# A change to a kernel

A Trainium2 kernel in raw Bass. Each change is traced through the code before it is run; then its result is given, and at the end why.

## The kernel

This version passes the check below. Parts that the changes do not touch are left out, as marked.

~~~python
from contextlib import ExitStack, contextmanager
import concourse.bass as bass
from concourse import mybir
import numpy as np
ALU = mybir.AluOpType
ACT = mybir.ActivationFunctionType
F32 = mybir.dt.float32
F32R = mybir.dt.float32r
BF16 = mybir.dt.bfloat16
I32 = mybir.dt.int32
U32 = mybir.dt.uint32
AX_X = mybir.AxisListType.X
P = 128
B = 4
S = 512
Q = S // P
NT = B * Q
T = B * S
# ... lines 19 to 27 left out
        self.sem = sem
        self.base = 0
# ... lines 30 to 36 left out
def signal(core, name):
    if name not in core.signals:
        core.signals[name] = Signal(core.ctx.enter_context(core.nc.semaphore(name)))
    return core.signals[name]
def stage_ends(core, **totals):
    for name, total in totals.items():
        core.signals[name].base += total
def three_passes(pe, out, w_hi, w_lo, a_hi, a_lo, start=True):
    pe.matmul(out, w_hi, a_hi, start=start, stop=False, skip_group_check=True)
    pe.matmul(out, w_hi, a_lo, start=False, stop=False, skip_group_check=True)
    return pe.matmul(out, w_lo, a_hi, start=False, stop=True, skip_group_check=True)
def setup(core, x, ct, wmod):
    nc = core.nc
    sb = lambda name, shape, dt=F32: core.ctx.enter_context(nc.sbuf_tensor(name, shape, dt))
    core.x = sb("x_tok", [P, NT, P])
    core.h = sb("h_feat", [P, T])
    core.ident = sb("ident", [P, P])
    core.ident_bf = sb("ident_bf", [P, P], BF16)
    core.mask = sb("causal_mask", [P, P], BF16)
    core.gate_f = sb("gate_feat", [P, 2, LAYERS, B])
    core.own_tile = sb("own_tile", [P, S])
    core.ones = sb("ones", [P, P])
    core.ones_r = sb("ones_r", [P, P], F32R)
    core.shift = sb("shift", [P, LAYERS, 2, B])
    core.scale = sb("scale", [P, LAYERS, 2, B])
    core.gate = sb("gate", [P, LAYERS, 2, B, P])
    core.g_rows = nc.dram_tensor("g_rows", [17, T], F32).ap()
    core.zeros = sb("zeros", [P, 1024])
    core.slots_in = nc.dram_tensor("slots_in", [L3_SLOTS, P], F32).ap()
    core.slots_out = nc.dram_tensor("slots_out", [L3_SLOTS, P], F32).ap()
# ... lines 67 to 69 left out
    (loaded, consts, silu_c, mod_psum, mod_free, gate_step, gate_psum, by_act, by_dve) = (signal(core, n) for n in (
        "loaded", "consts", "silu_c", "mod_psum", "mod_free", "gate_step", "gate_psum", "gate_by_act", "gate_by_dve"))
    rows = [(l, k) for l in range(LAYERS) for k in range(2)]
    with ExitStack() as ctx:
        tmp = lambda name, shape, dt=F32: ctx.enter_context(nc.sbuf_tensor(name, shape, dt))
# ... lines 75 to 81 left out
        with nc.Block() as block:
            @block.sync
            def _(sp):
# ... lines 85 to 88 left out
                for k in range(ZERO_FILLS):
                    part = L3_SLOTS // ZERO_FILLS
                    sp.dma_start(core.slots_in[k * part:(k + 1) * part, :].rearrange("(p r) d -> p (r d)", p=P),
                                 core.zeros[:]).then_inc(zeroed.sem, 16)
                sp.wait_ge(*x_loaded(16))
            @block.gpsimd
            def _(pool):
                pool.memset(core.zeros[:], 0.0).then_inc(consts.sem, 1)
# ... lines 97 to 102 left out
                pool.affine_select(out=core.own_tile[:], in_=core.own_tile[:], compare_op=ALU.not_equal, fill=1.0,
                                   base=0, pattern=[[-1, Q], [0, P]], channel_multiplier=1).then_inc(consts.sem, 1)
                for m in (core.ident, core.ident_bf):
                    pool.affine_select(out=m[:], in_=m[:], compare_op=ALU.not_equal, fill=1.0, base=0,
                                       pattern=[[-1, P]], channel_multiplier=1).then_inc(consts.sem, 1)
                pool.affine_select(out=core.mask[:], in_=core.mask[:], compare_op=ALU.is_ge, fill=NEG, base=0,
                                   pattern=[[-1, P]], channel_multiplier=1).then_inc(consts.sem, 1)
            @block.scalar
            def _(act):
                act.wait_ge(*loaded(32))
                act.activation(sc[:], c_sb[:], ACT.Silu).then_inc(silu_c.sem, 1)
                for n, (l, k) in enumerate(rows):
                    if n % 2:
                        act.wait_ge(*gate_psum(n + 1))
                        act.copy(core.gate[:, l, k], gate_ps[:, n % 4]).then_inc(by_act.sem, 1)
# ... lines 118 to 136 left out
            def _(dve):
# ... lines 138 to 148 left out
                for half in range(2):
                    dve.tensor_copy(core.shift[:, :, half, :], mod_ps[:, 2 + 2 * half]).then_inc(mod_free.sem, 1)
# ... lines 151 to 156 left out
    stage_ends(core, loaded=32, x_loaded=16, consts=CONSTS, silu_c=1, mod_psum=1, mod_free=4, gate_step=4,
               gate_psum=2 * LAYERS, gate_by_act=LAYERS, gate_by_dve=LAYERS)
def layer_norm(core, layer, half):
# ... lines 160 to 163 left out
    with ExitStack() as ctx:
        tmp = lambda name, shape, dt=F32: ctx.enter_context(nc.sbuf_tensor(f"{name}_{layer}{half}", shape, dt))
# ... lines 166 to 176 left out
        with nc.Block() as block:
# ... lines 178 to 210 left out
            def _(act):
# ... lines 212 to 220 left out
                def modulate(b):
                    act.wait_ge(*tr(b + 1))
                    act.activation(core.h[:, b * S:(b + 1) * S], ps[:, b % 2, :], ACT.Identity,
                                   bias=core.shift[:, layer, half, b:b + 1],
                                   scale=core.scale[:, layer, half, b:b + 1]).then_inc(done.sem, 1)
# ... lines 226 to 243 left out
    stage_ends(core, ln_stats=B, ln_aggr=B, ln_var=B, ln_std=B, ln_rstd=B, ln_shift=B, ln_normed_dve=B,
# ... lines 245 to 247 left out
def values(core, name, source, w, bias, width):
    nc = core.nc
    loaded, vps, va, vd, v_ones = (signal(core, n) for n in ("loaded", "v_psum", "v_by_act", "v_by_dve", "v_ones"))
    w_cleared = signal(core, "w_cleared")
# ... lines 252 to 257 left out
    with ExitStack() as ctx:
        w_sb = ctx.enter_context(nc.sbuf_tensor(f"wv_{name}", [P, width], F32))
# ... lines 260 to 305 left out
    stage_ends(core, loaded=16 if bias is None else 32, v_psum=len(jobs), v_by_act=len(jobs) // 2,
             v_by_dve=len(jobs) // 2, v_ones=2,
             w_cleared=0 if bias is None else 1)
def values_by_parts(core, name, w, width):
    nc = core.nc
    loaded, vps, va, vd, w_high, w_split, h_high, h_split = (signal(core, n) for n in (
# ... lines 312 to 314 left out
    with ExitStack() as ctx:
        tmp = lambda n, dt=F32: ctx.enter_context(nc.sbuf_tensor(f"{n}_{name}", [P, width], dt))
        w_sb, w_hi, w_lo = tmp("wv"), tmp("wv_high", F32R), tmp("wv_low", F32R)
# ... lines 318 to 321 left out
        with nc.Block() as block:
# ... lines 323 to 326 left out
            def _(pe):
                for n, (t, c) in enumerate(jobs):
                    if t == 0:
                        pe.wait_ge(*w_split(c + 1))
# ... lines 331 to 335 left out
                    three_passes(pe, ps[:, n % 4, :], core.h_hi[:, at], core.h_lo[:, at], w_hi[:, columns(c)],
                                 w_lo[:, columns(c)]).then_inc(vps.sem, 1)
            @block.scalar
            def _(act):
                def high(b):
                    act.copy(core.h_hi[:, tokens(b)], core.h[:, tokens(b)]).then_inc(h_high.sem, 1)
                high(0)
                act.wait_ge(*loaded(16))
                for c in range(width // C):
                    act.copy(w_hi[:, columns(c)], w_sb[:, columns(c)]).then_inc(w_high.sem, 1)
                for n, (t, c) in enumerate(jobs):
                    if t % Q == 0 and c == 0 and t // Q + 1 < B:
                        high(t // Q + 1)
                    if n % 2:
                        act.wait_ge(*vps(n + 1))
                        act.copy(v[:, t, columns(c)], bank(n)).then_inc(va.sem, 1)
            @block.vector
            def _(dve):
# ... lines 354 to 358 left out
                for c in range(width // C):
                    dve.wait_ge(*w_high(c + 1))
                    dve.tensor_tensor(w_lo[:, columns(c)], w_sb[:, columns(c)], w_hi[:, columns(c)].bitcast(F32),
                                      ALU.subtract).then_inc(w_split.sem, 1)
                for n, (t, c) in enumerate(jobs):
                    if t % Q == 0 and c == 0 and t // Q + 1 < B:
                        low(t // Q + 1)
                    if n % 2 == 0:
                        dve.wait_ge(*vps(n + 1))
                        dve.tensor_copy(v[:, t, columns(c)], bank(n)).then_inc(vd.sem, 1)
    stage_ends(core, loaded=16, v_psum=len(jobs), v_by_act=len(jobs) // 2, v_by_dve=len(jobs) // 2,
               w1_high=width // C, w1_split=width // C, h_high=B, h_split=B)
def wide_attention(core, layer, causal, wq, wk, wo, bo):
# ... lines 372 to 391 stand in the diff
        k_a, k_b = tmp("k_parts_a", [P, 4, S], F32R), tmp("k_parts_b", [P, 4, S], F32R)
        pt = tmp("probs_t", [P, 4, Q, S])
# ... lines 394 to 407 stand in the diff
        in_batch = lambda g: g % G
        keys = lambda i: (i + 1) * P if causal else S
        seen = lambda i: slice(i * P if causal else 0, S)
        half = lambda j: slice(j % 2 * 64, j % 2 * 64 + 64)
        other = lambda j: half(j + 1)
        max_rows = lambda j: slice(other(j).start, other(j).start + Q)
        turned = s_ps[0:Q, 1, 0:P]
        with nc.Block() as block:
# ... lines 416 to 443 stand in the diff
                    pool.wait_ge(*probs((j + 1) * Q))
                    pool.tensor_tensor(tick[:], core.zeros[:, 0:1], core.zeros[:, 0:1], ALU.add)
                    for i in range(Q):
                        own = pt[:, j % 4, i, i * P:(i + 1) * P]
                        last = pool.affine_select(out=own, in_=own, compare_op=ALU.is_ge, fill=0.0, base=0,
                                                  pattern=[[1, P]], channel_multiplier=-1)
                    last.then_inc(masked.sem, 1)
                    pool.wait_ge(*masked(j + 1))
                def sum_keys(j):
                    a, out = pt[:, j % 4], key_sums(j)
                    if j >= 4:
                        pool.wait_ge(*z_full(j // 2 - 1))
                    n = j * (Z_STEPS - 1)
                    if causal:
                        pool.tensor_copy(out[:, 0:P], a[:, 0, 0:P]).then_inc(z_step.sem, 1)
                        n += 1
                    else:
                        pool.wait_ge(*probs(j * Q + 2))
                    pool.tensor_tensor(out[:, seen(1)], a[:, 0, seen(1)], a[:, 1, seen(1)], ALU.add).then_inc(z_step.sem, 1)
                    for c in range(2, Q):
                        n += 1
                        pool.wait_ge(*z_step(n))
                        if not causal:
                            pool.wait_ge(*probs(j * Q + c + 1))
                        last = pool.tensor_tensor(out[:, seen(c)], out[:, seen(c)], a[:, c, seen(c)], ALU.add)\
# ... lines 469 to 487 stand in the diff
                    if b:
                        pool.wait_ge(*x_biased(b))
                    pool.tensor_tensor(bog[:], bo_sb[:], core.gate[:, layer, 0, b, :], ALU.mult).then_inc(bo_gated.sem, 1)
                    pool.wait_ge(*bo_gated(b + 1))
                    xb = core.x[:, Q * b:Q * b + Q, :]
                    pool.tensor_tensor(xb, xb, bog[:].unsqueeze(1).broadcast_to([P, Q, P]), ALU.add)\
                        .then_inc(x_biased.sem, 1)
                for j in range(NJ + 1):
# ... lines 496 to 502 left out
            def _(pe):
                def project(g, m, made):
                    s, tokens = g % 2, slice(batch(g) * S, batch(g) * S + S)
                    if m == 0:
                        pe.wait_ge(*w_split(g + 1))
                    if made is not None:
                        pe.wait_ge(*made)
                    three_passes(pe, qk_ps[:], w_hi[:, s, m, :], w_lo[:, s, m, :], core.h_hi[:, tokens],
                                 core.h_lo[:, tokens]).then_inc((k_full if m else q_full).sem, 1)
                def scores(j, i):
# ... lines 513 to 515 left out
                    if i == 1 and j:
                        pe.wait_ge(*max_placed(j))
                    if j or i >= 2:
                        pe.wait_ge(*neg_max(j * Q + i - 1))
                    mm = pe.matmul(s_ps[:, i % 2, 0:keys(i)], q_st[:, j % QR, i * P:(i + 1) * P], k_a[:, j % 4, 0:keys(i)],
                                   start=True, stop=True)
                    if causal:
                        mm = pe.matmul(s_ps[:, i % 2, i * P:(i + 1) * P], core.ident_bf[:], core.mask[:], start=False,
                                       stop=True, skip_group_check=True)
# ... lines 525 to 531 stand in the diff
                    into = p_ps[:, i % 2, seen(i)]
                    pe.matmul(into, k_a[:, j % 4, i * P:(i + 1) * P], q_st[:, j % QR, seen(i)], start=True, stop=False)
                    if i == 0:
                        pe.wait_ge(*k_made(j + 1))
                        pe.wait_ge(*max_placed(j + 1))
                    pe.matmul(into, k_b[:, j % 4, i * P:(i + 1) * P], q_b[:, j % QR, seen(i)], start=False, stop=True)\
                      .then_inc(probs_full.sem, 1)
                def times_v(g, c):
                    if c == 0:
                        pe.wait_ge(*ctx_made(g))
                    pe.wait_ge(*(masked(2 * g + 2) if causal else probs((2 * g + 1) * Q + c + 1)))
                    for h in range(2):
                        j = 2 * g + h
                        f = (in_batch(g) * 2 + h) * DV
                        mm = pe.matmul(o_ps[half(h), seen(c)], core.v[:, batch(g) * Q + c, f:f + DV], pt[:, j % 4, c, seen(c)],
                                       start=c == 0, stop=c == Q - 1, skip_group_check=True)
                    if c == Q - 1:
# ... lines 549 to 565 stand in the diff
                        pe.wait_ge(*y_gated(batch(g)))
                    for q in range(Q):
                        mm = pe.matmul(y_ps[:, q * P:(q + 1) * P], ctx_t[:, q * P:(q + 1) * P], wo_sb[:, in_batch(g), :],
                                       start=in_batch(g) == 0 and q == 0, stop=in_batch(g) == G - 1,
                                       skip_group_check=True)
                    mm.then_inc(y_full.sem, 1)
                def window(j):
                    g = (j - 3) // 2
                    has_v = j >= 3 and g < NG
                    chunk = 0 if j % 2 else 2
                    has_t = 1 <= j <= NJ
                    if j < NJ:
# ... lines 578 to 591 stand in the diff
                        scores(j, 2)
                    if has_v:
# ... lines 594 to 601 stand in the diff
                        scores_t(j - 1, 3)
                    if j % 2:
                        if j >= 5:
                            project_out((j - 5) // 2)
                        if (j + 3) // 2 < NG:
                            project((j + 3) // 2, 0, k_made(j + 3))
                    elif j // 2 + 1 < NG:
                        project(j // 2 + 1, 1, q_made(j + 4))
# ... lines 610 to 613 left out
                for j in range(NJ + 4):
                    window(j)
            @block.scalar
            def _(act):
                def high_of_q(j):
                    if j % 2 == 0:
                        act.wait_ge(*q_full(j // 2 + 1))
                    act.mul(q_b[half(j), j % QR, :], qk_ps[half(j), :], SCALE)
                    act.mul(q_st[half(j), j % QR, :], qk_ps[half(j), :], SCALE).then_inc(q_high.sem, 1)
                def high_of_k(j, rows):
                    if j % 2 == 0:
                        act.wait_ge(*k_full(j // 2 + 1))
                    return act.copy(k_a[rows(j), j % 4, :], qk_ps[half(j), :])
                def exps(j, i):
                    act.wait_ge(*probs_full(j * Q + i + 1))
                    if i == 0 and j >= 4:
# ... lines 630 to 642 stand in the diff
                        for h in (2 * t, 2 * t + 1):
                            if j % 2 == 0:
                                high_of_q(h)
                            else:
# ... lines 647 to 665 stand in the diff
                def low_of_q(j):
                    dve.wait_ge(*q_high(j + 1))
                    dve.scalar_tensor_tensor(q_st[other(j), j % QR, :], qk_ps[half(j), :], SCALE,
                                             q_st[half(j), j % QR, :].bitcast(F32), ALU.mult, ALU.subtract)\
                       .then_inc(q_made.sem, 1)
                def low_of_k(j):
                    dve.wait_ge(*k_high(j + 1))
                    dve.tensor_tensor(k_b[half(j), j % 4, :], qk_ps[half(j), :], k_a[half(j), j % 4, :].bitcast(F32),
                                      ALU.subtract).then_inc(k_made.sem, 1)
                def maxima(j, i):
                    dve.wait_ge(*s_full(j * Q + i + 1))
                    dve.tensor_reduce(nm[:, j % 2, i:i + 1], s_ps[:, i % 2, 0:keys(i)], AX_X, ALU.max, negate=True)\
                       .then_inc(neg_max.sem, 1)
                def place_max(j):
                    dve.wait_ge(*max_turned(j + 1))
                    tiles = lambda a: a.rearrange("p (t c) -> p t c", t=Q)
                    dve.tensor_tensor(tiles(q_b[max_rows(j), j % QR, :]), turned.unsqueeze(1).broadcast_to([Q, Q, P]),
# ... lines 683 to 691 stand in the diff
                    dve.tensor_tensor(ctx_t[:], o_ps[:], rzb, ALU.mult).then_inc(ctx_made.sem, 1)
                def add_to_x(b):
                    dve.wait_ge(*y_full(G * (b + 1)))
                    dve.wait_ge(*ctx_made(min(G * (b + 1) + 1, NG)))
                    dve.tensor_tensor(yg, y_ps[:].rearrange("p (q d) -> p q d", q=Q),
                                      core.gate[:, layer, 0, b, :].unsqueeze(1).broadcast_to([P, Q, P]), ALU.mult)\
                       .then_inc(y_gated.sem, 1)
                    dve.wait_ge(*y_gated(b + 1))
                    dve.wait_ge(*x_biased(b + 1))
                    xb = core.x[:, Q * b:Q * b + Q, :]
                    dve.tensor_tensor(xb, xb, yg, ALU.add).then_inc(x_added.sem, 1)
                def window(j):
                    t, g = j // 2 + 1, (j - 4) // 2
# ... lines 705 to 710 stand in the diff
                        if j < NJ:
# ... lines 712 to 719 stand in the diff
                for h in range(2):
                    low_of_q(h)
                for h in range(2):
                    low_of_k(h)
# ... lines 724 to 733 stand in the diff
    nc = core.nc
    hpg = HEADS // groups
    Q_STEP = 4
    hv = hpg * dv
    split8 = minus is not None
    KK = wk.shape[1]
    NG = B * groups
    (loaded, out_scaled, x_biased, q_full, k_full, q_plain, k_plain, q_high, k_high, q_made, k_made, s_full,
     neg_max, diag_made, probs_full, probs, o_full, sums_inverse, ctx_ready, ctx_t_full, ctx_turned, y_full, x_added,
     q_cleared) = (signal(core, n) for n in (
         "loaded", "out_scaled", "x_biased", "q_full", "k_full", "q_plain", "k_plain", "q_high", "k_high", "q_made",
         "k_made", "s_full", "neg_max", "diag_made", "probs_full", "probs", "o_full", "sums_inverse", "ctx_ready",
         "ctx_t_full", "ctx_turned", "y_full", "x_added", "q_cleared"))
    wslot = [signal(core, "weights_slot0"), signal(core, "weights_slot1")]
    loads = 16 * (5 if split8 else 2)
    rows_cleared = signal(core, "rows_cleared")
    masked, b_cleared, max_turned, max_placed = (signal(core, n) for n in (
        "masked", "b_cleared", "max_turned", "max_placed"))
    w_high, w_split = signal(core, "w_high"), signal(core, "w_split")
    clears = (KK < P) + 2 * (hv < P)
    with ExitStack() as ctx:
        tmp = lambda name, shape, dt=F32: ctx.enter_context(nc.sbuf_tensor(f"{name}_{layer}", shape, dt))
        psum = lambda name, shape: ctx.enter_context(nc.psum_tensor(f"{name}_{layer}", shape, F32))
        wq_s = tmp("wq_slot", [P, 2, P])
        wk_s = tmp("wk_slot", [P, 2, P])
        if not split8:
            w_hi, w_lo = tmp("w_high", [P, 2, 2, P], F32R), tmp("w_low", [P, 2, 2, P], F32R)
# ... lines 761 to 768 left out
        bog = tmp("bo_gated", [P, B, P])
# ... lines 770 to 778 left out
        nm = tmp("neg_max", [P, 2, Q])
# ... lines 780 to 788 left out
        batch = lambda g: g // groups
        in_batch = lambda g: g % groups
# ... lines 791 to 793 left out
        half = lambda h: slice(h % 2 * 64, h % 2 * 64 + 64)
        other = lambda h: half(h + 1)
# ... lines 796 to 799 left out
        with nc.Block() as block:
            @block.sync
            def _(sp):
                sp.dma_start(wo_sb[:], wo.rearrange("g f n -> f g n")).then_inc(loaded.sem, 16)
                sp.dma_start(bo_sb[:], bo.broadcast_to([P, P])).then_inc(loaded.sem, 16)
# ... lines 805 to 808 left out
                def load(g, s):
                    sp.dma_start(wq_s[:, s, :], wq[in_batch(g), :, :]).then_inc(wslot[s].sem, 16)
                    sp.dma_start(wk_s[0:KK, s, :], wk[in_batch(g), :, :]).then_inc(wslot[s].sem, 16)
                if KK < P:
                    sp.wait_ge(*rows_cleared(1))
                load(0, 0)
                load(1, 1)
                with sp.Fori(1, NG // 2) as i:
                    for s in range(2):
                        sp.wait_ge(*(k_full if split8 else w_split)(2 * (i - 1) + s + 1))
                        load(2 * i + s, s)
            @block.gpsimd
            def _(pool):
                def split(g, s):
                    pool.wait_ge(*wslot[s](32 * (g // 2) + 32))
                    if not (isinstance(g, int) and g < 2):
                        pool.wait_ge(*k_full(g - 2 + 1))
                    for m, w in enumerate((wq_s, wk_s)):
                        last = pool.tensor_tensor(w_hi[:, s, m, :], w[:, s, :], core.zeros[:, 0:P], ALU.add)
                    last.then_inc(w_high.sem, 1)
                    pool.wait_ge(*w_high(g + 1))
                    for m, w in enumerate((wq_s, wk_s)):
                        last = pool.tensor_tensor(w_lo[:, s, m, :], w[:, s, :], w_hi[:, s, m, :].bitcast(F32),
                                                  ALU.subtract)
                    last.then_inc(w_split.sem, 1)
# ... lines 834 to 842 left out
                if KK < P:
                    pool.memset(wk_s[:], 0.0).then_inc(rows_cleared.sem, 1)
# ... lines 845 to 850 left out
                for b in range(B):
                    pool.tensor_tensor(wog[0:hv, b], wo_sb[:],
                                       core.gate[0:hv, layer, 0, b, :].unsqueeze(1).broadcast_to([hv, groups, P]),
# ... lines 854 to 858 left out
                for b in range(B):
                    xb = core.x[:, Q * b:Q * b + Q, :]
                    pool.tensor_tensor(xb, xb, bog[:, b, :].unsqueeze(1).broadcast_to([P, Q, P]), ALU.add)\
                        .then_inc(x_biased.sem, 1)
                if causal or not split8:
                    def select(g, h, i):
                        n = (g * hpg + h) * Q + i
                        pool.wait_ge(*probs(n + 1))
# ... lines 867 to 869 left out
                        pool.affine_select(out=own, in_=own, compare_op=ALU.is_ge, fill=0.0, base=0, pattern=[[1, P]],
                                           channel_multiplier=-1).then_inc(masked.sem, 1)
# ... lines 872 to 884 left out
            def _(pe):
# ... lines 886 to 891 left out
                def project_q(g, s, turned):
                    pe.wait_ge(*(wslot[s](32 * (g // 2) + 32) if split8 else w_split(g + 1)))
                    if turned is not None:
                        pe.wait_ge(*turned)
                    project(turn_ps[:], 0, wq_s, core.h, g, s).then_inc(q_full.sem, 1)
                def project_k(g, s, added):
                    if added is not None:
                        pe.wait_ge(*added)
                    project(add_ps[:], 1, wk_s, k_source, g, s).then_inc(k_full.sem, 1)
                def scores(g, s, h, i):
# ... lines 902 to 905 left out
                    if not (among_first(g, h, 1) and i < 2):
                        pe.wait_ge(*neg_max(n - 1))
# ... lines 908 to 914 left out
                def scores_t(g, s, h, i):
                    j = g * hpg + h
                    if not (among_first(g, h, 1) and i < 2):
                        pe.wait_ge(*probs(j * Q + i - 1))
# ... lines 919 to 923 left out
                    if i == 0:
                        pe.wait_ge(*(diag_made((j + 1) * Q) if split8 else max_placed(j + 1)))
# ... lines 926 to 932 left out
                    mm.then_inc(probs_full.sem, 1)
                def turn_max(g, h):
                    pe.wait_ge(*neg_max((g * hpg + h + 1) * Q))
                    pe.matmul(turned_max(h), nm[:, h % 2, :], core.ident[:].rearrange("p (a c) -> p a c", a=Q),
                              start=True, stop=True).then_inc(max_turned.sem, 1)
                def times_v(g, h, i):
                    j = g * hpg + h
                    pe.wait_ge(*(masked(j * Q + i + 1) if causal else probs((j + 1) * Q)))
# ... lines 941 to 948 left out
                    if i == Q - 1:
                        mm.then_inc(o_full.sem, 1)
# ... lines 951 to 957 left out
                def project_out(g, left):
# ... lines 959 to 963 left out
                    mm.then_inc(y_full.sem, 1)
# ... lines 965 to 1021 left out
            def _(act):
                def high_of_q(g, s, h):
                    if h == 0:
                        act.wait_ge(*q_full(g + 1))
                    if split8 and h == 0:
                        act.activation(q_f[:], turn_ps[:], ACT.Identity, scale=q_scale,
                                       bias=qb_s[:, bass.ds(in_batch(g), 1)]).then_inc(q_plain.sem, 1)
# ... lines 1029 to 1045 left out
                def exps(g, h, i):
                    n = (g * hpg + h) * Q + i
                    act.wait_ge(*probs_full(n + 1))
                    act.activation(pt[:, h % 2, i, seen_by(i)], p_ps[:, i % 2, seen_by(i)], ACT.Exp)\
                        .then_inc(probs.sem, 1)
# ... lines 1051 to 1187 left out
    stage_ends(core, loaded=loads, weights_slot0=16 * NG, weights_slot1=16 * NG, out_scaled=2 * B, x_biased=B,
               q_full=NG, k_full=NG, q_plain=NG if split8 else 0, k_plain=NG if split8 else 0,
# ... lines 1190 to 1195 left out
               max_turned=0 if split8 else heads,
               max_placed=0 if split8 else heads,
               w_high=0 if split8 else NG, w_split=0 if split8 else NG)
def route(core, layer, E, gate_w, gate_b, kind, source=None, chosen=None, weights=None):
    nc = core.nc
    K = 3 if kind == "renormed" else 2
    loaded, full, step, to_exp, exped, iotas = (signal(core, n) for n in
                                                ("loaded", "logits_full", "dve_step", "to_exp", "exped", "iotas"))
    g_cleared = signal(core, "g_cleared")
    counts = {}
    with ExitStack() as ctx:
        tmp = lambda name, shape, dt=F32: ctx.enter_context(nc.sbuf_tensor(f"{name}_r{layer}", shape, dt))
# ... lines 1208 to 1225 left out
        with nc.Block() as block:
# ... lines 1227 to 1252 left out
            def _(dve):
# ... lines 1254 to 1259 left out
                exps = 0
# ... lines 1261 to 1338 left out
    stage_ends(core, loaded=16 if gate_b is None else 32, logits_full=1, dve_step=counts["step"], to_exp=counts["exps"],
             exped=counts["exps"], g_cleared=2 if chosen is None else 0, iotas=2 if kind == "renormed" else 1)
class ExpertWeights:
    def __init__(self, core, ctx, layer, w1, w2, mult=None):
        tmp = lambda name, shape, dt=F32: ctx.enter_context(core.nc.sbuf_tensor(f"{name}_e{layer}", shape, dt))
        self.w1, self.w2, self.mult, self.zeros = w1, w2, mult, core.zeros
# ... lines 1345 to 1354 left out
    def load(self, sp, e, s):
        sp.dma_start(self.w1_s[:, s, :], self.w1[e, :, :]).then_inc(self.slot[s].sem, 16)
        sp.dma_start(self.w2_s[:, s, :], self.w2[e, :, :]).then_inc(self.slot[s].sem, 16)
        if self.mult is not None:
            sp.dma_start(self.mu_s[:, s, :], self.mult[e, :, :]).then_inc(self.slot[s].sem, 16)
# ... lines 1360 to 1372 left out
def gate_rows(core, layer, E, b2):
    nc = core.nc
    loaded, turned, g_copied, g_stored = (signal(core, n) for n in ("loaded", "g_turned", "g_copied", "g_stored"))
# ... lines 1376 to 1398 left out
    stage_ends(core, loaded=0 if b2 is None else 16, g_turned=B, g_copied=B, g_stored=16)
def experts(core, layer, E, FR, FB, func, weights, b1=None, biased=True):
# ... lines 1401 to 1407 left out
        signal(core, n) for n in (
         "h_high", "h_split", "up_full", "activated", "product_made", "weighed", "a_high", "a_made", "down_done",
         "y_copied", "y_turned"))
# ... lines 1411 to 1415 left out
    with ExitStack() as ctx:
        tmp = lambda name, shape, dt=F32: ctx.enter_context(nc.sbuf_tensor(f"{name}_e{layer}", shape, dt))
# ... lines 1418 to 1437 left out
        with nc.Block() as block:
            @block.sync
            def _(sp):
# ... lines 1441 to 1444 left out
                def load_token_weights(e, s, k):
                    if old(e, 2):
                        sp.wait_ge(*weighed((e - 2) * U + (k + 1) * U // 2))
                    half = slice(k * T // 2, (k + 1) * T // 2)
# ... lines 1449 to 1616 left out
    stage_ends(core, h_high=B, h_split=B, up_full=units, activated=units, product_made=units if glu else 0,
               weighed=units, a_high=units, a_made=units, down_done=units, w1_high=E, w1_split=E,
               w2_scaled=E if weights.mult is not None else 0, w2_high=E, w2_split=E, y_copied=B, y_turned=B,
               weights_slot0=16 * loads * ((E + 1) // 2), weights_slot1=16 * loads * (E // 2),
# ... lines 1621 to 1625 left out
    loaded, full, gelu, lat = (signal(core, n) for n in ("loaded", "lat_psum", "lat_gelu", "lat_made"))
# ... lines 1627 to 1663 left out
    stage_ends(core, loaded=32, lat_psum=B, lat_gelu=B, lat_made=B, lat_rest_set=2)
def rms_norm(core, name, layer, half, eps, w, out_tok, out_feat):
    nc = core.nc
    names = ("loaded", "squared", "sq_summed", "rms_step", "rms_root", "h_turned", "h_scaled", "n_turned", "n_made")
    (loaded, squared, summed, step, root, h_turned, h_scaled, n_turned, n_made) = (signal(core, n) for n in names)
    with ExitStack() as ctx:
        tmp = lambda nm, shape, dt=F32: ctx.enter_context(nc.sbuf_tensor(f"{nm}_{name}", shape, dt))
# ... lines 1671 to 1676 left out
        s_ps = ctx.enter_context(nc.psum_tensor(f"rms_s_{name}", [P, NT], F32))
# ... lines 1678 to 1738 left out
    stage_ends(core, loaded=16, squared=B, sq_summed=1, rms_step=2 + B, rms_root=1, h_turned=B, h_scaled=B, n_turned=B,
             n_made=B)
# ... lines 1741 to 1745 left out
    (loaded, p_full, uz_made, sg_made, ud_full, ut_made, dt_made, step, y_made, out_full, out_added, cleared) = (
        signal(core, n) for n in names)
    with ExitStack() as ctx:
        tmp = lambda nm, shape, dt=F32: ctx.enter_context(nc.sbuf_tensor(f"gs_{nm}", shape, dt))
# ... lines 1750 to 1840 left out
    stage_ends(core, loaded=128, gs_cleared=4, p_full=B, uz_made=B, sg_made=B, ud_full=B, ut_made=B, dt_made=B, scan_step=3 * B,
             y_made=B, out_full=B, out_added=B)
def dispatch(core, hot, ws, idx_f, slot, tokens):
# ... lines 1844 to 1847 left out
    E = L3_E
    counts = {}
    with ExitStack() as ctx:
        tmp = lambda name, shape, dt=F32: ctx.enter_context(nc.sbuf_tensor(f"d_{name}", shape, dt))
# ... lines 1852 to 1854 left out
        before = tmp("before", [P, NT, E], BF16)
# ... lines 1856 to 1860 left out
        with nc.Block() as block:
            @block.gpsimd
            def _(pool):
                pool.memset(ones[:], 1.0).then_inc(tri_set.sem, 1)
                pool.wait_ge(*tri_set(1))
                pool.affine_select(out=tri[:], in_=ones[:], compare_op=ALU.is_gt, fill=0.0, base=0, pattern=[[1, P]],
                                   channel_multiplier=-1).then_inc(tri_set.sem, 1)
# ... lines 1868 to 1914 left out
    stage_ends(core, dve_step=counts["step"], tri_set=2, m_set=1, r_set=NT, pos_full=1, slot_set=1, scattered=32 * NT,
             slots_zeroed=16 * ZERO_FILLS)
def slot_experts(core, rms_w, w13, w2, y_next):
    nc = core.nc
    G = 4
# ... lines 1920 to 1923 left out
    (loaded, xb_turned, xt_made, gu_full, silu_made, hh_made, yb_full, yb_copied) = (signal(core, n) for n in names)
# ... lines 1925 to 1932 left out
        tmp = lambda name, shape, dt=F32: ctx.enter_context(nc.sbuf_tensor(f"se_{name}", shape, dt))
# ... lines 1934 to 2048 left out
    stage_ends(core, loaded=16, hh_cleared=1, y_cleared=1,
             xb_turned=NW, xt_made=NW, gu_full=NW, silu_made=NW, hh_made=NW, yb_full=NW, yb_copied=NW,
             ring_slot0=12 * NW, ring_slot1=12 * NW, ring_slot2=12 * NW, ring_slot3=12 * NW,
             stored_even=8 * NW, stored_odd=8 * NW)
def combine(core, xn, ws, slot, y, w_gate, w_up, w_down):
# ... lines 2054 to 2056 left out
    (loaded, gu_full, silu_made, hh_made, shared_full, step) = (signal(core, n) for n in names)
    gathered = [signal(core, f"gathered{b}") for b in range(B)]
    with ExitStack() as ctx:
        tmp = lambda name, shape, dt=F32: ctx.enter_context(nc.sbuf_tensor(f"cm_{name}", shape, dt))
# ... lines 2061 to 2065 left out
        sh = ctx.enter_context(nc.psum_tensor("cm_sh", [P, B, S], F32))
        with nc.Block() as block:
# ... lines 2068 to 2103 left out
            def _(dve):
# ... lines 2105 to 2111 left out
                for b in range(B):
                    dve.wait_ge(*shared_full(b + 1))
                    dve.wait_ge(*gathered[b](16 * 2 * Q))
                    for k in range(2):
                        for q in range(Q):
                            t = b * Q + q
                            base = sh[:, b, q * P:(q + 1) * P] if k == 0 else acc[:, t, :]
# ... lines 2119 to 2302 left out
~~~

## The check

Each version is built for the chip and then run in the instruction-level simulator with its race detector on. The run must end, and the outputs must be finite and agree with the reference within bounds. A version can fail by a data race, a semaphore race, a deadlock, NaN or inf, wrong values, a read of memory that it has not written, or a refusal by the build. The simulator fills memory that was never written with NaN and refuses most reads of bytes that still belong to an earlier tile.

## Change 1, to the kernel above

~~~diff
--- before.py
+++ after.py
@@ -372,20 +372,20 @@
     nc = core.nc
     G, DV, SCALE = 8, 64, 64 ** -0.5
     NG, NJ = B * G, B * HEADS
-    QR = 5
+    QR, WS = 5, 3
     (loaded, x_biased, bo_gated, q_full, k_full, q_high, k_high, q_made, k_made, s_full, neg_max, max_turned, max_placed,
-     probs_full, probs, masked, z_step, z_summed, z_full, z_inverse, z_spread, z_copied, o_full, ctx_made, y_full, y_gated, x_added,
+     probs_full, probs, masked, z_step, z_summed, z_full, z_inverse, z_spread, o_full, ctx_made, y_full, y_gated, x_added,
      w_high, w_split, cleared) = (signal(core, n) for n in (
          "loaded", "x_biased", "bo_gated", "q_full", "k_full", "q_high", "k_high", "q_made", "k_made", "s_full", "neg_max",
-         "max_turned", "max_placed", "probs_full", "probs", "masked", "z_step", "z_summed", "z_full", "z_inverse", "z_spread", "z_copied", "o_full",
+         "max_turned", "max_placed", "probs_full", "probs", "masked", "z_step", "z_summed", "z_full", "z_inverse", "z_spread", "o_full",
          "ctx_made", "y_full", "y_gated", "x_added", "w_high", "w_split", "b_cleared"))
-    wslot = [signal(core, "weights_slot0"), signal(core, "weights_slot1")]
-    CLEARS = 9
+    wslot = [signal(core, f"weights_slot{n}") for n in range(WS)]
+    CLEARS = 8
     Z_STEPS = Q if causal else Q - 1
     with ExitStack() as ctx:
         tmp = lambda name, shape, dt=F32: ctx.enter_context(nc.sbuf_tensor(f"{name}_{layer}", shape, dt))
         psum = lambda name, shape: ctx.enter_context(nc.psum_tensor(f"{name}_{layer}", shape, F32))
-        wq_s, wk_s = tmp("wq_slot", [P, 2, P]), tmp("wk_slot", [P, 2, P])
+        wq_s, wk_s = tmp("wq_slot", [P, WS, P]), tmp("wk_slot", [P, WS, P])
         w_hi, w_lo = tmp("w_high", [P, 2, 2, P], F32R), tmp("w_low", [P, 2, 2, P], F32R)
         wo_sb, bo_sb, bog = tmp("wo_sb", [P, G, P]), tmp("bo_sb", [P, P]), tmp("bo_gated", [P, P])
         q_st, q_b = tmp("q_parts", [P, QR, S], F32R), tmp("q_parts_b", [P, QR, S], F32R)
@@ -394,14 +394,14 @@
         zs = tmp("key_sums", [P, 2, S])
         rz = tmp("z_inverse", [P, P])
         to_rows = tmp("z_to_rows", [P, 2, 32])
-        nm = tmp("neg_max", [P, 2, Q])
+        nm = tmp("neg_max", [P, 2, Q], F32R)
+        ident_r = tmp("ident_r", [P, P], F32R)
         tick = tmp("tick", [P, 1])
         ctx_t = tmp("ctx_t", [P, S])
-        yg = core.h[:, 2 * S:3 * S].rearrange("p (q d) -> p q d", q=Q)
+        yg = core.h[:, 3 * S:4 * S].rearrange("p (q d) -> p q d", q=Q)
         rzb = core.h[:, 2 * S:3 * S]
-        more_sums = core.h[:, 0:S], core.h[:, 3 * S:4 * S]
+        more_sums = core.h[:, 0:S], core.h[:, S:2 * S]
         key_sums = lambda j: zs[:, j % 2, :] if j % 4 < 2 else more_sums[j % 2]
-        spread = core.h[:, S:2 * S].rearrange("p (q d) -> p q d", q=Q)
         s_ps, p_ps = psum("s_ps", [P, 2, S]), psum("p_ps", [P, 2, S])
         qk_ps, o_ps, z_ps, y_ps = (psum(n, [P, S]) for n in ("qk_ps", "o_ps", "z_ps", "ya_ps"))
         batch = lambda g: g // G
@@ -416,28 +416,41 @@
             @block.sync
             def _(sp):
                 def load(g):
-                    sp.dma_start(wq_s[:, g % 2, :], wq[in_batch(g), :, :]).then_inc(wslot[g % 2].sem, 16)
-                    sp.dma_start(wk_s[:, g % 2, :], wk[in_batch(g), :, :]).then_inc(wslot[g % 2].sem, 16)
-                load(0)
-                load(1)
+                    sp.dma_start(wq_s[:, g % WS, :], wq[in_batch(g), :, :]).then_inc(wslot[g % WS].sem, 16)
+                    sp.dma_start(wk_s[:, g % WS, :], wk[in_batch(g), :, :]).then_inc(wslot[g % WS].sem, 16)
+                def spread_totals(g):
+                    sp.wait_ge(*z_inverse(g + 1))
+                    if g:
+                        sp.wait_ge(*ctx_made(g))
+                    for c in range(Q):
+                        for h in range(2):
+                            row = 32 * c + 16 * h
+                            sp.dma_start(rzb[half(h), c * P:(c + 1) * P], rz[row:row + 1, :].unsqueeze(1).broadcast_to([1, DV, P]))\
+                              .then_inc(z_spread.sem, 16)
+                for g in range(WS):
+                    load(g)
                 sp.dma_start(wo_sb[:], wo.rearrange("g f n -> f g n")).then_inc(loaded.sem, 16)
                 sp.dma_start(bo_sb[:], bo.broadcast_to([P, P])).then_inc(loaded.sem, 16)
-                for g in range(2, NG):
-                    sp.wait_ge(*w_split(g - 1))
-                    load(g)
+                sp.wait_ge(*w_split(1))
+                load(3)
+                for g in range(NG):
+                    if g + 4 < NG:
+                        sp.wait_ge(*w_split(g + 2))
+                        load(g + 4)
+                    spread_totals(g)
             @block.gpsimd
             def _(pool):
                 def split(g):
-                    s = g % 2
-                    pool.wait_ge(*wslot[s](32 * (g // 2) + 32))
+                    s, r = g % 2, g % WS
+                    pool.wait_ge(*wslot[r](32 * (g // WS) + 32))
                     if g >= 2:
                         pool.wait_ge(*k_full(g - 1))
                     for m, w in enumerate((wq_s, wk_s)):
-                        last = pool.tensor_tensor(w_hi[:, s, m, :], w[:, s, :], core.zeros[:, 0:P], ALU.add)
+                        last = pool.tensor_tensor(w_hi[:, s, m, :], w[:, r, :], core.zeros[:, 0:P], ALU.add)
                     last.then_inc(w_high.sem, 1)
                     pool.wait_ge(*w_high(g + 1))
                     for m, w in enumerate((wq_s, wk_s)):
-                        last = pool.tensor_tensor(w_lo[:, s, m, :], w[:, s, :], w_hi[:, s, m, :].bitcast(F32),
+                        last = pool.tensor_tensor(w_lo[:, s, m, :], w[:, r, :], w_hi[:, s, m, :].bitcast(F32),
                                                   ALU.subtract)
                     last.then_inc(w_split.sem, 1)
                 def select(j):
@@ -469,19 +482,15 @@
                                    .then_inc((z_step if c < Q - 1 else z_summed).sem, 1)
                 split(0)
                 split(1)
-                pool.memset(spread, 0.0).then_inc(cleared.sem, 1)
+                pool.tensor_tensor(ident_r[:], core.ident[:], core.zeros[:, 0:P], ALU.add).then_inc(cleared.sem, 1)
                 pool.memset(to_rows[:], 0.0).then_inc(cleared.sem, 1)
                 pool.wait_ge(*cleared(2))
-                pool.affine_select(out=spread.rearrange("p q (h d) -> p q h d", h=2),
-                                   in_=spread.rearrange("p q (h d) -> p q h d", h=2), compare_op=ALU.not_equal, fill=1.0,
-                                   base=0, pattern=[[-32, Q], [-16, 2], [0, DV]], channel_multiplier=1)\
-                    .then_inc(cleared.sem, 1)
                 for h in range(2):
                     pool.memset(to_rows[:, h, h * 16:h * 16 + 16], 1.0).then_inc(cleared.sem, 1)
                 for m in (q_b, k_b):
                     pool.memset(m[:].bitcast(F32), 0.0).then_inc(cleared.sem, 1)
                 for h in range(2):
-                    pool.wait_ge(*cleared(7 + h))
+                    pool.wait_ge(*cleared(6 + h))
                     pool.memset(k_b[max_rows(h), h::2, :].bitcast(F32), 1.0).then_inc(cleared.sem, 1)
                 pool.wait_ge(*loaded(32))
                 for b in range(B):
@@ -525,7 +534,7 @@
                     mm.then_inc(s_full.sem, 1)
                 def turn_max(j):
                     pe.wait_ge(*neg_max((j + 1) * Q))
-                    pe.matmul(turned, nm[:, j % 2, :], core.ident[:], start=True, stop=True).then_inc(max_turned.sem, 1)
+                    pe.matmul(turned, nm[:, j % 2, :], ident_r[:], start=True, stop=True).then_inc(max_turned.sem, 1)
                 def scores_t(j, i):
                     if j or i >= 2:
                         pe.wait_ge(*probs(j * Q + i - 1))
@@ -549,17 +558,12 @@
                         mm.then_inc(o_full.sem, 1)
                 def totals(g):
                     pe.wait_ge(*z_summed(2 * g + 2))
-                    pe.wait_ge(*ctx_made(g))
+                    pe.wait_ge(*z_inverse(g))
                     for h in range(2):
                         for c in range(Q):
                             mm = pe.matmul(z_ps[32 * c:32 * c + 32, 0:P], to_rows[:, h, :], key_sums(2 * g + h)[:, c * P:(c + 1) * P],
                                            start=h == 0, stop=h == 1, tile_position=(0, 32 * c), skip_group_check=True)
                     mm.then_inc(z_full.sem, 1)
-                def spread_totals(g):
-                    pe.wait_ge(*z_inverse(g + 1))
-                    for c in range(Q):
-                        mm = pe.matmul(z_ps[:, c * P:(c + 1) * P], spread[:, c, :], rz[:], start=True, stop=True)
-                    mm.then_inc(z_spread.sem, 1)
                 def project_out(g):
                     pe.wait_ge(*ctx_made(g + 1))
                     if in_batch(g) == 0:
@@ -578,14 +582,14 @@
                         scores(j, 0)
                     if has_t:
                         turn_max(j - 1)
+                    if has_v and chunk:
+                        totals(g)
                     if has_v:
                         times_v(g, chunk)
                     if has_t:
                         scores_t(j - 1, 0)
                     if j < NJ:
                         scores(j, 1)
-                    if has_v and chunk:
-                        totals(g)
                     if has_t:
                         scores_t(j - 1, 1)
                     if j < NJ:
@@ -594,8 +598,6 @@
                         times_v(g, chunk + 1)
                     if has_t:
                         scores_t(j - 1, 2)
-                    if has_v and chunk:
-                        spread_totals(g)
                     if j < NJ:
                         scores(j, 3)
                     if has_t:
@@ -630,13 +632,6 @@
                         act.wait_ge(*o_full((j - 4) // 2 + 1))
                         act.wait_ge(*z_summed(j - 3))
                     act.activation(pt[:, j % 4, i, seen(i)], p_ps[:, i % 2, seen(i)], ACT.Exp).then_inc(probs.sem, 1)
-                def copy_totals(g):
-                    act.wait_ge(*z_spread(g + 1))
-                    if g:
-                        act.wait_ge(*ctx_made(g))
-                    if in_batch(g) == 1 and batch(g):
-                        act.wait_ge(*x_added(batch(g)))
-                    act.copy(rzb, z_ps[:]).then_inc(z_copied.sem, 1)
                 def window(j):
                     t = j // 2 + 1
                     if t < NG and j < NJ:
@@ -647,19 +642,15 @@
                                 high_of_k(h, half)
                                 high_of_k(h, other).then_inc(k_high.sem, 1)
                     if 1 <= j <= NJ:
-                        for i in range(3):
+                        for i in range(Q):
                             exps(j - 1, i)
-                    if j % 2 == 0 and 4 <= j < 2 * NG + 4:
-                        copy_totals((j - 4) // 2)
-                    if 1 <= j <= NJ:
-                        exps(j - 1, 3)
                 act.wait_ge(*cleared(CLEARS))
                 for h in range(2):
                     high_of_q(h)
                 for h in range(2):
                     high_of_k(h, half)
                     high_of_k(h, other).then_inc(k_high.sem, 1)
-                for j in range(NJ + 4):
+                for j in range(NJ + 1):
                     window(j)
             @block.vector
             def _(dve):
@@ -683,9 +674,11 @@
                                       tiles(core.own_tile[0:Q, :]), ALU.mult).then_inc(max_placed.sem, 1)
                 def invert(g):
                     dve.wait_ge(*z_full(g + 1))
+                    if g:
+                        dve.wait_ge(*z_spread(128 * g))
                     dve.reciprocal(rz[:], z_ps[:, 0:P]).then_inc(z_inverse.sem, 1)
                 def normalise(g):
-                    dve.wait_ge(*z_copied(g + 1))
+                    dve.wait_ge(*z_spread(128 * (g + 1)))
                     dve.wait_ge(*o_full(g + 1))
                     if g:
                         dve.wait_ge(*y_full(g))
@@ -705,6 +698,8 @@
                     ends = j % 2 == 0 and 0 <= g < NG
                     if 1 <= j <= NJ:
                         place_max(j - 1)
+                    if ends:
+                        invert(g)
                     for i in range(Q):
                         if i == 3 and ends:
                             normalise(g)
@@ -712,8 +707,6 @@
                             maxima(j, i)
                         if j < NJ and t < NG and i in (1, 2):
                             (low_of_k if j % 2 else low_of_q)(2 * t + i - 1)
-                        if i == 0 and ends:
-                            invert(g)
                     if j % 2 == 0 and j >= 6 and ((j - 6) // 2) % G == G - 1:
                         add_to_x(((j - 6) // 2) // G)
                 dve.wait_ge(*cleared(CLEARS))
@@ -724,10 +717,10 @@
                 for j in range(NJ + 4):
                     window(j)
                 add_to_x(B - 1)
-    stage_ends(core, loaded=32, weights_slot0=16 * NG, weights_slot1=16 * NG, x_biased=B, bo_gated=B, q_full=NG, k_full=NG,
+    stage_ends(core, loaded=32, **{f"weights_slot{n}": 32 * len(range(n, NG, WS)) for n in range(WS)}, x_biased=B, bo_gated=B, q_full=NG, k_full=NG,
                q_high=NJ, k_high=NJ, q_made=NJ, k_made=NJ, s_full=NJ * Q, neg_max=NJ * Q, max_turned=NJ, max_placed=NJ,
                probs_full=NJ * Q, probs=NJ * Q, masked=NJ if causal else 0, z_step=NJ * (Z_STEPS - 1), z_summed=NJ, z_full=NG,
-               z_inverse=NG, z_spread=NG, z_copied=NG, o_full=NG, ctx_made=NG, y_full=NG, y_gated=B, x_added=B, w_high=NG, w_split=NG,
+               z_inverse=NG, z_spread=128 * NG, o_full=NG, ctx_made=NG, y_full=NG, y_gated=B, x_added=B, w_high=NG, w_split=NG,
                b_cleared=CLEARS)
 def attention(core, layer, groups, dv, causal, k_source, wq, wk, wo, bo, q_bias=None, k_bias=None, minus=None,
               q_scale=1.0, k_scale=1.0):
~~~

### Trace

1. The hunks, in order.
- Names: `WS = 3` is added and `z_copied` goes. `wslot` becomes three semaphores, `CLEARS` goes from 9 to 8, and `wq_s`/`wk_s` get three slots.
- Tiles: `nm` becomes F32R and `ident_r` is new. `yg` moves to `core.h[:, 3S:4S]`, the second of `more_sums` moves to `S:2S`, and `spread` goes.
- SP: loads go to slot g % 3. `spread_totals` becomes eight DMAs from `rz` to `rzb`, each adding 16 to `z_spread`.
- Pool: `split` reads slot r. `ident_r` is made, and the `spread` memset and select go. The waits become `cleared(6 + h)`.
- PE: `turn_max` uses `ident_r`. `totals` waits on `z_inverse(g)` and moves before `times_v`. The PE spread goes.
- ACT: `copy_totals` goes, and the loop ends at NJ + 1.
- DVE: `invert` moves before the maxima and waits on `z_spread(128 * g)`. `normalise` waits on `z_spread(128 * (g + 1))`.
- The totals in `stage_ends` change.

2. Weight slots. `load(3)` follows `w_split(1)`, and slot 0 was last read by `split(0)`. In trip g, `load(g + 4)` follows `w_split(g + 2)`, so `split(g + 1)` has finished with slot (g+1) % 3 = (g+4) % 3. For g = 4 the load enters slot 1 and `split(4)` waits for 32*(4//3)+32 = 64, both its DMAs and the earlier pair. The last is `load(31)` in trip 27, slot 1, where the wait is 352. Could a later pair fill an earlier count? No: it is issued only after the split that waited for the full earlier count.

3. Totals at NG = 32 (`NJ` = 64 with two heads per g). Slots 0, 1 and 2 hold 11, 11 and 10 loads, giving 352, 352 and 320, which is `32 * len(range(n, 32, 3))`. `z_spread` receives 8*16*32 = 4096 = 128 * NG.

4. Clears. The order is `ident_r` 1, `to_rows` 2, its ones 3 and 4, `q_b` 5, `k_b` 6, row fills 7 and 8. `cleared(6)` therefore covers the `k_b` memset, and `CLEARS` = 8. Can PE read `ident_r` early? `turn_max` waits for `neg_max`, and DVE starts with `cleared(CLEARS)`, so the write comes first.

5. F32R operands of `turn_max`. `nm` is written as F32R by `tensor_reduce` and `ident_r` as F32R by `tensor_tensor`, so both have rounding producers. The stationary operand is [128, 4], the moving one [128, 128], and the output is 4 partitions by 128 fp32 columns in one bank. The value ends in `q_b`, already F32R, so rounding earlier costs nothing notable. The operation is a max and sums nothing. Whether the builder objects to an F32R output of a max cannot be settled from the code; the Trainium skill does not say.

6. The scratch in `core.h`. Key sums use 0:S and S:2S, `rzb` 2S:3S and `yg` 3S:4S, all disjoint. PE projects from `h_hi` and `h_lo`, so `core.h` is free. Key sums of head 4 reuse those of head 0 after `z_full(1)`, and head 6 those of head 2 after `z_full(2)`.

7. Values of the spread. `to_rows[:, h, 16h:16h+16]` puts head h's sums in rows 32c+16h to 32c+16h+15, as `z_ps[32 * c:32 * c + 32, 0:P]` is filled. The DMA takes `row = 32 * c + 16 * h` and repeats it into `rzb[half(h), c * P:(c + 1) * P]`. Eight DMAs cover 2 x 64 partitions by 4 x 128 columns, the whole tile. `o_ps[half(h)]` has the same head layout.

8. Legality of that DMA. The source is [1, 64, 128] with a zero step in the middle, the destination [64, 128]; both have 8192 elements. The Trainium skill's DMA page lets a source repeat, and only the destination's dim 0 walks partitions. It runs SBUF to SBUF, fp32 to fp32, from SP, so no cast or PSUM is involved. The differing rank is a residual builder question.

9. Ordering of `rz` and `rzb`. The DMAs of g wait on `z_inverse(g + 1)` (write of `rz`) and `ctx_made(g)` (last read of `rzb`). `invert(g)` waits for 128g, so every earlier DMA has read `rz`. `normalise(g)` waits for 128(g+1). Can increments of g+1 satisfy that wait? They need `z_inverse(g + 2)`, whose `invert(g + 1)` waits for 128(g+1). The wait is for a full count, which the DMA page demands. This closes.

10. `z_ps`. `totals(g)` rewrites it after `z_inverse(g)`, the read by `invert(g - 1)`. No other PE write to this bank remains, and ACT no longer reads it. `invert(g)` follows `z_full(g + 1)`.

11. `yg` across batches. The removed ACT wait on `x_added` also separated old `yg` reads from `rzb` writes, and the regions are now distinct. Next `yg` write: same DVE, a whole batch later, and it waits on `y_full`, which PE reaches only after `ctx_made` increments made after the earlier add. The Trainium skill calls DVE's queue strict FIFO. This closes.

12. Deadlock, first trips. At PE window 4, `scores(4,0)`, `turn_max(3)` and `totals(0)` run. `z_summed(2)` needs probs of heads 0 and 1, made in windows 1 and 2. DVE window 4: `place_max(3)`, `invert(0)`, `maxima(4,0)`. PE needs `neg_max` of `maxima(4,0)` only at `scores(4,2)`, after `totals(0)`, so moving both ahead matches. SP issues the eight DMAs after `z_inverse(1)`. `normalise(0)` at i = 3 waits for `times_v(0,3)`, behind `scores(4,2)` and before `scores(4,3)`, so nothing circular.

13. Loads behind spreads. `load(5)` is queued after `spread_totals(0)`, hence after `z_inverse(1)` in window 4. `split(5)` must wait for `k_full(4)`, that is `project(3,1)` at the end of PE window 4, after `totals(0)`. Generally `load(g+4)` needs window 2g+2's `z_inverse(g)`, and `split(g+4)` needs `project(g+2,1)` at the end of that window. Pool's own order is left out, but its `split(g+4)` could never sit ahead of the sums that `totals(g-1)` needs, since that PE queue order held before too. No cycle.

14. Last trips. PE window 66 does `totals(31)`, DVE window 66 `invert(31)` and `normalise(31)`, PE window 67 `project_out(31)`, then `add_to_x(3)`. SP reaches trip 31 with no load. ACT has nothing after window 64, as `exps(63, ·)` is in window 64.

15. Space. Growth is 1024 for the third slots plus 512 for `ident_r`. In bytes, assuming LAYERS = 4 (its value is left out), persistent tiles come to 41344, `h_hi`/`h_lo` 16384 and a 1024-wide fp32 `v` 65536, together 123264. The stage's own tiles come to about 89408. The sum is 212672 against about 212,800 (about 208 KiB): it fits by little more than 100 bytes, with layer count, dtype of `v` and unprinted tiles assumed. A real risk, but not shown to overflow.

16. Weighing. The riskiest new access is the DMA read of `rz` with its write of `rzb`, closed by `dve.wait_ge(*z_spread(128 * (g + 1)))` and `sp.wait_ge(*ctx_made(g))`. No race, cycle or wrong index was found. What remains is refusal by the build, over space, DMA rank or the F32R reduce. The forecast is a pass.

Verdict before the run: it passes the check (chance of passing: 66 in 100).

### Result

The version passed the check. It also gave the right result on a Trainium2 chip.

## Why change 1 passed

A near version deadlocked:

~~~text
DeadlockException: Deadlock detected!
simulate(): machine quiescent with 24 timeline(s) still parked — deadlock:
  core 0 I-1059: parked on SemWait { wait: SyncWait { sync_type: semaphore, id: 157, ant_name: Some("weights_slot1"), wait_mode: sem_ge_imm, wait_value: Some(64), wait_reg: None }, receive_overhead_ns: 8 }
  core 0 I-1949: parked on SemWait { wait: SyncWait { sync_type: semaphore, id: 154, ant_name: Some("w_split"), wait_mode: sem_ge_imm, wait_value: Some(4), wait_reg: None }, receive_overhead_ns: 12 }
[cut]
~~~

From that version to this one (the hunks that bear on the fault; one other is left out):

~~~diff
--- before.py
+++ after.py
@@ -373,5 +373,5 @@
     G, DV, SCALE = 8, 64, 64 ** -0.5
     NG, NJ = B * G, B * HEADS
-    QR = 5
+    QR, WS = 5, 3
     (loaded, x_biased, bo_gated, q_full, k_full, q_high, k_high, q_made, k_made, s_full, neg_max, max_turned, max_placed,
      probs_full, probs, masked, z_step, z_summed, z_full, z_inverse, z_spread, o_full, ctx_made, y_full, y_gated, x_added,
@@ -380,5 +380,5 @@
          "max_turned", "max_placed", "probs_full", "probs", "masked", "z_step", "z_summed", "z_full", "z_inverse", "z_spread", "o_full",
          "ctx_made", "y_full", "y_gated", "x_added", "w_high", "w_split", "b_cleared"))
-    wslot = [signal(core, "weights_slot0"), signal(core, "weights_slot1")]
+    wslot = [signal(core, f"weights_slot{n}") for n in range(WS)]
     CLEARS = 8
     Z_STEPS = Q if causal else Q - 1
@@ -386,5 +386,5 @@
         tmp = lambda name, shape, dt=F32: ctx.enter_context(nc.sbuf_tensor(f"{name}_{layer}", shape, dt))
         psum = lambda name, shape: ctx.enter_context(nc.psum_tensor(f"{name}_{layer}", shape, F32))
-        wq_s, wk_s = tmp("wq_slot", [P, 2, P]), tmp("wk_slot", [P, 2, P])
+        wq_s, wk_s = tmp("wq_slot", [P, WS, P]), tmp("wk_slot", [P, WS, P])
         w_hi, w_lo = tmp("w_high", [P, 2, 2, P], F32R), tmp("w_low", [P, 2, 2, P], F32R)
         wo_sb, bo_sb, bog = tmp("wo_sb", [P, G, P]), tmp("bo_sb", [P, P]), tmp("bo_gated", [P, P])
@@ -417,6 +417,6 @@
             def _(sp):
                 def load(g):
-                    sp.dma_start(wq_s[:, g % 2, :], wq[in_batch(g), :, :]).then_inc(wslot[g % 2].sem, 16)
-                    sp.dma_start(wk_s[:, g % 2, :], wk[in_batch(g), :, :]).then_inc(wslot[g % 2].sem, 16)
+                    sp.dma_start(wq_s[:, g % WS, :], wq[in_batch(g), :, :]).then_inc(wslot[g % WS].sem, 16)
+                    sp.dma_start(wk_s[:, g % WS, :], wk[in_batch(g), :, :]).then_inc(wslot[g % WS].sem, 16)
                 def spread_totals(g):
                     sp.wait_ge(*z_inverse(g + 1))
@@ -428,26 +428,28 @@
                             sp.dma_start(rzb[half(h), c * P:(c + 1) * P], rz[row:row + 1, :].unsqueeze(1).broadcast_to([1, DV, P]))\
                               .then_inc(z_spread.sem, 16)
-                load(0)
-                load(1)
+                for g in range(WS):
+                    load(g)
                 sp.dma_start(wo_sb[:], wo.rearrange("g f n -> f g n")).then_inc(loaded.sem, 16)
                 sp.dma_start(bo_sb[:], bo.broadcast_to([P, P])).then_inc(loaded.sem, 16)
+                sp.wait_ge(*w_split(1))
+                load(3)
                 for g in range(NG):
-                    if g + 2 < NG:
-                        sp.wait_ge(*w_split(g + 1))
-                        load(g + 2)
+                    if g + 4 < NG:
+                        sp.wait_ge(*w_split(g + 2))
+                        load(g + 4)
                     spread_totals(g)
             @block.gpsimd
             def _(pool):
                 def split(g):
-                    s = g % 2
-                    pool.wait_ge(*wslot[s](32 * (g // 2) + 32))
+                    s, r = g % 2, g % WS
+                    pool.wait_ge(*wslot[r](32 * (g // WS) + 32))
                     if g >= 2:
                         pool.wait_ge(*k_full(g - 1))
                     for m, w in enumerate((wq_s, wk_s)):
-                        last = pool.tensor_tensor(w_hi[:, s, m, :], w[:, s, :], core.zeros[:, 0:P], ALU.add)
+                        last = pool.tensor_tensor(w_hi[:, s, m, :], w[:, r, :], core.zeros[:, 0:P], ALU.add)
                     last.then_inc(w_high.sem, 1)
                     pool.wait_ge(*w_high(g + 1))
                     for m, w in enumerate((wq_s, wk_s)):
-                        last = pool.tensor_tensor(w_lo[:, s, m, :], w[:, s, :], w_hi[:, s, m, :].bitcast(F32),
+                        last = pool.tensor_tensor(w_lo[:, s, m, :], w[:, r, :], w_hi[:, s, m, :].bitcast(F32),
                                                   ALU.subtract)
                     last.then_inc(w_split.sem, 1)
~~~

The riskiest point is that one in-order SP stream now carries both the weight loads and `spread_totals`, which begins with `sp.wait_ge(*z_inverse(g + 1))`.

The near version queued `load(3)` in trip 1, behind `spread_totals(0)`, which waits for `z_inverse(1)`. That needs `totals(0)`, which PE issues in window 4. In window 3, however, PE runs `project(3, 0, ...)`, whose `pe.wait_ge(*w_split(g + 1))` asks for 4. `split(3)` asks for 32 * (3 // 2) + 32 = 64 on slot 1, which only `load(3)` can supply. Both waits are in the message: I-1059 on `weights_slot1` 64 and I-1949 on `w_split` 4. The SP wait is likely among the lines cut.

Here `sp.wait_ge(*w_split(1))` and `load(3)` stand before the loop, and trip g issues `load(g + 4)` before `spread_totals(g)`. The load then follows `w_split(g + 2)`, whose `split(g + 1)` needs no more of PE than `project(g, 1, ...)` in window 2g - 2, and `z_inverse(g)`, whose `totals(g - 1)` is in PE window 2g + 2, while `project(g + 4, 0, ...)` comes in window 2g + 5. In the near version `load(g + 2)` had the same predecessor but was needed in window 2g + 1.

Three slots keep the early loads safe: `load(g + 4)` reuses the slot of `split(g + 1)`, covered by `w_split(g + 2)`. The rule, that a queue stops at its first unmet wait, follows from the code and the message.

The trace in hindsight. The forecast was right. Step 13 decided it, with step 2 for slot reuse. Step 13 looked at the right place but followed `split(5)` only to `k_full(4)`. It did not place the PE consumer, `project(5, 0, ...)` in window 7, nor `project(3, 0, ...)` in window 3, where the near version stops. Its closing claim about Pool's order was inferred from the PE order of the earlier passing version, as Pool's own order is left out. Step 16 then named the `rz`/`rzb` DMAs as riskiest, not the queue order. Step 15 assumed LAYERS, the type of `v` and unprinted tiles. The result settles the build doubts over space, DMA rank and the F32R reduce for this version; the chip result was right as well.

To carry over. When waiting DMAs are added to a queue that also issues prefetch loads, find for each load the window where PE first needs it, and check that every wait ahead of it on that queue is met in an earlier window.
